# Phase 1 reordering across the Scalar, Vector and Tensor engines: pad spreading, normalisation, the high/low split and finer waits around the projection matmuls

A Trainium2 kernel in raw Bass, reviewed for correctness before it was run.

## The reference

~~~python
import numpy as np
import jax
import jax.numpy as jnp
def _softmax(x, axis=-1):
    return jax.nn.softmax(x, axis=axis)
def _gelu(x):
    return jax.nn.gelu(x, approximate=True)
def _silu(x):
    return jax.nn.silu(x)
def _sigmoid(x):
    return jax.nn.sigmoid(x)
def _layernorm(x, axis=-1, eps=1e-05):
    m = jnp.mean(x, axis=axis, keepdims=True)
    v = jnp.var(x, axis=axis, keepdims=True)
    return (x - m) / jnp.sqrt(v + eps)
def _scatter_add(tgt, idx, src, axis=0):
    return tgt.at[idx].add(src)
def _segment_sum(src, seg, n):
    return jax.ops.segment_sum(src, seg, n)
kernel_name = 'mk_adaln_d1_jaxref_r2_1b9895'
def setup_inputs(seed: int=0):
    np.random.seed(seed)
    _w = jnp.asarray
    def _L0_attn_setup():
        import jax, jax.numpy as jnp
        import numpy as np
        B, T, C, H = (2, 512, 512, 16)
        D = C // H
        EPS = 1e-06
        key = jax.random.key(seed)
        k1, k2, k3, k4, k5 = jax.random.split(key, 5)
        s = 0.02
        return {'x': jax.random.normal(k1, (B, T, C), dtype=jnp.float32), 'w_qkv': jax.random.normal(k2, (3 * C, C), dtype=jnp.float32) * s, 'b_qkv': jax.random.normal(k3, (3 * C,), dtype=jnp.float32) * s, 'w_out': jax.random.normal(k4, (C, C), dtype=jnp.float32) * s, 'b_out': jax.random.normal(k5, (C,), dtype=jnp.float32) * s}
    _L0_attn_in = _L0_attn_setup()
    def _L0_ffn_setup():
        import jax, jax.numpy as jnp
        import numpy as np
        DIM = 512
        HIDDEN = 1536
        SCALE = 1.0 / 127.0
        def _dequant(w_int, dtype):
            return w_int.astype(dtype) * jnp.asarray(SCALE, dtype)
        key = jax.random.key(seed)
        k_x, k_g, k_u, k_d = jax.random.split(key, 4)
        x = jax.random.normal(k_x, (4, 1024, DIM), dtype=jnp.float32)
        w_gate = jax.random.randint(k_g, (HIDDEN, DIM), -127, 128, dtype=jnp.int32)
        w_up = jax.random.randint(k_u, (HIDDEN, DIM), -127, 128, dtype=jnp.int32)
        w_down = jax.random.randint(k_d, (DIM, HIDDEN), -127, 128, dtype=jnp.int32)
        return {'x': x, 'w_gate': w_gate, 'w_up': w_up, 'w_down': w_down}
    _L0_ffn_in = _L0_ffn_setup()
    _L0_c = _w((lambda *s: np.random.randn(*s).astype(np.float32) * 0.05)(1, 512))
    _L0_wmod = _w((lambda *s: np.random.randn(*s).astype(np.float32) * 0.05)(512, 6 * 512) * 512 ** (-0.5))
    _d = {'L0_attn_x': _L0_attn_in['x'], 'L0_attn_w_qkv': _L0_attn_in['w_qkv'], 'L0_attn_b_qkv': _L0_attn_in['b_qkv'], 'L0_attn_w_out': _L0_attn_in['w_out'], 'L0_attn_b_out': _L0_attn_in['b_out'], 'L0_ffn_w_gate': _L0_ffn_in['w_gate'], 'L0_ffn_w_up': _L0_ffn_in['w_up'], 'L0_ffn_w_down': _L0_ffn_in['w_down'], 'L0_c': _L0_c, 'L0_wmod': _L0_wmod}
    _x0 = _d['L0_attn_x']
    _d['L0_attn_x'] = jax.random.normal(jax.random.fold_in(jax.random.key(seed), 1), (1, 8192, 512), dtype=_x0.dtype)
    del _x0
    return _d
def reference(L0_attn_x, L0_attn_w_qkv, L0_attn_b_qkv, L0_attn_w_out, L0_attn_b_out, L0_ffn_w_gate, L0_ffn_w_up, L0_ffn_w_down, L0_c, L0_wmod):
    def _L0_attn_ref(x, w_qkv, b_qkv, w_out, b_out):
        import jax, jax.numpy as jnp
        import numpy as np
        B, T, C, H = (2, 512, 512, 16)
        D = C // H
        EPS = 1e-06
        b, t, c = x.shape
        qkv = x @ w_qkv.T + b_qkv
        q, k, v = jnp.split(qkv, 3, axis=-1)
        def to_heads(u):
            return u.reshape(b, t, H, D).transpose(0, 2, 1, 3).astype(jnp.float32)
        q, k, v = (to_heads(q), to_heads(k), to_heads(v))
        q_prime = jax.nn.elu(q) + 1.0
        k_prime = jax.nn.elu(k) + 1.0
        kv_cumsum = jnp.cumsum(jnp.einsum('bhtd,bhte->bhtde', k_prime, v), axis=2)
        context = jnp.einsum('bhtd,bhtde->bhte', q_prime, kv_cumsum)
        norm = jnp.einsum('bhtd,bhtd->bht', q_prime, jnp.cumsum(k_prime, axis=2))
        out = context / (norm[..., None] + EPS)
        out = out.astype(x.dtype).transpose(0, 2, 1, 3).reshape(b, t, c)
        return out @ w_out.T + b_out
    def _L0_ffn_ref(x, w_gate, w_up, w_down):
        import jax, jax.numpy as jnp
        import numpy as np
        DIM = 512
        HIDDEN = 1536
        SCALE = 1.0 / 127.0
        def _dequant(w_int, dtype):
            return w_int.astype(dtype) * jnp.asarray(SCALE, dtype)
        wg = _dequant(w_gate, x.dtype)
        wu = _dequant(w_up, x.dtype)
        wd = _dequant(w_down, x.dtype)
        gate = jnp.einsum('bsd,hd->bsh', x, wg)
        up = jnp.einsum('bsd,hd->bsh', x, wu)
        h = jax.nn.silu(gate) * up
        return jnp.einsum('bsh,dh->bsd', h, wd)
    x = L0_attn_x
    mod = (_silu(L0_c) @ L0_wmod).reshape(L0_c.shape[0], 6, 1, -1)
    sa, ca, ga, sb, cb, gb = (mod[:, 0], mod[:, 1], mod[:, 2], mod[:, 3], mod[:, 4], mod[:, 5])
    ga = (2 * (ga >= 0) - 1) * jnp.maximum(jnp.abs(ga), 0.25)
    gb = (2 * (gb >= 0) - 1) * jnp.maximum(jnp.abs(gb), 0.25)
    h = _layernorm(x, axis=-1) * (1 + ca) + sa
    x = x + ga * _L0_attn_ref(h, L0_attn_w_qkv, L0_attn_b_qkv, L0_attn_w_out, L0_attn_b_out)
    h = _layernorm(x, axis=-1) * (1 + cb) + sb
    x = x + gb * _L0_ffn_ref(h, L0_ffn_w_gate, L0_ffn_w_up, L0_ffn_w_down)
    return x
_drawn_inputs = setup_inputs
def setup_inputs(seed=0):
    import zlib
    import numpy as np
    out = dict(_drawn_inputs(seed))
    spreads = {}
    factors = {'L0_attn_w_qkv': 8.0, 'L0_attn_b_qkv': 8.0, 'L0_attn_w_out': 8.0, 'L0_attn_b_out': 8.0}
    for name, (base, spread) in spreads.items():
        noise = np.random.default_rng([zlib.crc32(name.encode()), seed]).standard_normal(out[name].shape)
        drawn = base * np.exp(spread * noise) if base else spread * noise
        out[name] = jnp.asarray(drawn.astype(out[name].dtype))
    for name, factor in factors.items():
        out[name] = (out[name] * factor).astype(out[name].dtype)
    return out
~~~

## The kernel before

This version passed the check below.

Parts that the change does not touch are left out, as marked.

~~~python
from contextlib import ExitStack
import concourse.bass as bass
from concourse import mybir
F32 = mybir.dt.float32
F32R = mybir.dt.float32r
I32 = mybir.dt.int32
ALU = mybir.AluOpType
ACT = mybir.ActivationFunctionType
P = 128
HD = 32
HG = P // HD
HV = HD + 1
LN_EPS = 1e-5
ATTN_EPS = 1e-6
W_SCALE = 1.0 / 127.0
W_HELD = 4096.0
AX = mybir.AxisListType.X
def adaln_block(nc, x, wqkv_t, b_qk, b_v, wout_t, b_out, w_ffn, c_in, wmod_t, out):
    T, C = x.shape
    F = w_ffn.shape[0] // 3 // C
    wg_t, wu_t = (w_ffn[i * C * F:(i + 1) * C * F].rearrange("(k p n) -> p k n", p=P, n=F) for i in (0, 1))
    wd_t = w_ffn[2 * C * F:3 * C * F].rearrange("(k p n) -> p k n", p=P, n=C)
    KC = C // P
    KF = F // P
    H = C // HD
    GV = HG * HV
    CH = P
    TB = 2 * CH
    NB = T // TB
    NT = 4
    FB = NT * P
    NF = T // FB
    assert NB % 2 == 0 and NB >= 6 and NF % 2 == 0 and KC == 4 and KF % 2 == 0
    MID = 1
    SCORE_ORDER = (2, 3, 0, 1)
    TURN_AT = KF - 4
    turn_bank = (6, 7, 4, 5)
    NP = 3 * C * F // (NB * P)
# ... lines 39 to 41 left out
    x1_dram = nc.dram_tensor("x1_dram", (T, C), F32, kind="Internal").ap()
    x1_chunks = x1_dram.rearrange("(n p) c -> n p c", p=P)
    x1_blocks = x1_dram.rearrange("(n t p) c -> n p t c", p=P, t=NT)
    gates_dram = nc.dram_tensor("gates_dram", (2, C), F32, kind="Internal").ap()
    out_blocks = out.rearrange("(n t p) c -> n p t c", p=P, t=NT)
    with ExitStack() as ctx:
        def sem(name):
            return ctx.enter_context(nc.semaphore(name))
# ... lines 50 to 86 left out
        qpad_l = at("qpad_l", (P, KC, HG, CH), F32R, stage_at + (KC * F + KC * HG * CH) * 4)
        assert KC * F == KC * 3 * C and HG * CH == C
        phase1_at = top[0]
        xb = sb("xb", (P, 2, 2, C), F32)
# ... lines 91 to 146 left out
        bank = [ctx.enter_context(nc.psum_tensor(f"bank{b}", (P, 512), F32)) for b in range(8)]
# ... lines 148 to 184 left out
        hh_ready = sem("hh_ready")
        hl_ready = sem("hl_ready")
        qk_done = sem("qk_done")
        qk_read = sem("qk_read")
        elu_parts = sem("elu_parts")
        qk_ready = sem("qk_ready")
        k_turned = sem("k_turned")
        k_rows_ready = sem("k_rows_ready")
# ... lines 193 to 196 left out
        pad_l_ready = sem("pad_l_ready")
        scores_done = sem("scores_done")
        masked_ready = sem("masked_ready")
        context_done = sem("context_done")
# ... lines 201 to 206 left out
        ctx_h_ready = sem("ctx_h_ready")
        ctx_l_ready = sem("ctx_l_ready")
        out_done = sem("out_done")
        xres_loaded = [sem("xres_loaded0"), sem("xres_loaded1")]
# ... lines 211 to 256 left out
        def _(sp):
# ... lines 258 to 260 left out
            BY_TILE, BY_ROW = "(k p) c -> p k c", "(p k) c -> p k c"
# ... lines 262 to 287 left out
            def store_x1(chunk, c):
                sp.wait_ge(x1_ready, chunk + 1)
                sp.dma_start(x1_chunks[chunk], xres[:, c]).then_inc(x1_stored[c], 16)
            def step(i, half, parity, first, has_x, has_proj):
                if not first:
                    sp.wait_ge(piece_read, 2 * i)
                sp.dma_start(piece[:], w_pieces[i]).then_inc(piece_loaded, 16)
                if has_x:
                    sp.wait_ge(xn_ready, 2 * i + 2)
                    sp.dma_start(xb[:, parity], x_blocks[i + 2]).then_inc(x_loaded[parity], 16)
                if not has_proj:
                    sp.wait_ge(xn_ready, 2 * NB)
                    sp.dma_start(x1b[0][:], x1_blocks[0]).then_inc(x1_loaded[0], 16)
# ... lines 301 to 333 left out
        def _(pool):
# ... lines 335 to 351 left out
            def residual(chunk, loads, c):
                pool.wait_ge(xres_loaded[c], 16 * loads)
                if isinstance(chunk, int) and chunk == 0:
                    pool.wait_ge(gab_ready, 1)
                pool.tensor_tensor(xres[:, c], xres[:, c], gab_rows[:], ALU.add).then_inc(xres_ready, 1)
# ... lines 357 to 367 left out
            scale_wmod(4)
            def step(i, half, parity, first, has_x, has_proj):
                if not has_proj:
                    pool.wait_ge(v_done, 2 * NB)
                    pool.dma_start(wu[:], wu_t).then_inc(wu_loaded, 16)
# ... lines 373 to 375 left out
                residual(2 * i, i + 1, 0)
                if has_x:
                    rstd_of(i + 2)
                residual(2 * i + 1, i + 1, 1)
# ... lines 380 to 400 left out
        def _(act):
            act.wait_ge(c_loaded, 16)
            act.activation(silu_rows[:], products[:], ACT.Silu).then_inc(silu_ready, 1)
            def turn_in(m, banks=ring):
                for u in range(2):
                    act.wait_ge(x_turned, 2 * m + u + 1)
                    if u == 0:
                        act.wait_ge(hl_ready, 2 * m)
                    for q in range(2):
                        k = 2 * u + q
# ... lines 411 to 421 left out
            def elu(n, g, b):
                act.wait_ge(qk_done, 4 * n + g + 1)
                if g >= 2:
                    act.wait_ge(qk_ready, 4 * n + g - 1)
                for s in range(2):
                    act.activation(e_part[:, g % 2, s], ring[b][:, s * TB:(s + 1) * TB], ACT.Relu,
# ... lines 428 to 430 left out
                                          bias=bqk_cols[:, s * KC + g:s * KC + g + 1])
                last.then_inc(qk_read, 1)
                act.wait_ge(qk_read, 4 * n + g + 1)
                act.activation(e_part[:, g % 2], e_part[:, g % 2], ACT.Exp, scale=-1.0).then_inc(elu_parts, 1)
            def k_in(n, u, from_bank, parity):
                act.wait_ge(k_turned, 2 * n + u + 1)
                act.activation(k_rows[:, parity, :, 2 * u:2 * u + 2, :],
                               from_bank[:, :].rearrange("p (g c d) -> p c g d", g=2, c=2), ACT.Copy)\
                   .then_inc(k_rows_ready, 1)
            def spread_high(chunk, parity, c):
                for j in range(HG):
                    rows = slice(HD * j, HD * (j + 1))
                    act.activation(qpad_h[rows, :, j], qk[rows, parity, :, 0, c * CH:(c + 1) * CH], ACT.Copy)
                act.activation(k_h[:], qk[:, parity, :, 1, c * CH:(c + 1) * CH], ACT.Copy).then_inc(pad_h_ready, 1)
            def ctx_split(chunk, c, b):
                act.wait_ge(ctx_turned, chunk + 1)
                act.activation(ctx_h[:, c], ring[b][:, :].rearrange("p (k t) -> p k t", k=KC), ACT.Copy)\
                   .then_inc(ctx_h_ready, 1)
            def wqkv_high(k):
                act.wait_ge(wqkv_loaded[k], 16)
                act.activation(wqkv_h[:, k], stage_w[:, k], ACT.Copy).then_inc(wqkv_h_ready, 1)
            wqkv_high(0)
            act.wait_ge(cols_ready, 1)
            turn_in_first()
            for k in range(1, KC):
                wqkv_high(k)
            act.wait_ge(bias_cols_loaded, 16)
            act.wait_ge(neg_ready, 1)
            for g in range(3):
                elu(0, g, g % 2)
            k_in(0, 0, bank[0], 0)
            elu(0, 3, 1)
            turn_in(1, bank[2:4])
            act.wait_ge(pads_cleared, 1)
            act.wait_ge(qk_ready, 4)
            spread_high(0, 0, 0)
            k_in(0, 1, bank[1], 0)
            act.wait_ge(wout_scaled, 1)
            act.activation(wout_h[:], stage_m2[:, 2], ACT.Copy).then_inc(wout_h_ready, 1)
            def sum_wmod():
                for s, cols in ((3, mod_cols[:, 2 * KC:3 * KC]), (4, mod_cols[:, 3 * KC:4 * KC]), (5, gates[:, 1])):
                    act.wait_ge(wmod_scaled, s - 2)
                    for k in range(KC):
                        act.activation(stage_m2[:, s - 3, k], stage_m2[:, s - 3, k], ACT.Copy,
                                       accum_out=cols[:, k:k + 1]).then_inc(wmod_summed, 1)
            def step(i, half, parity, first, has_x, has_proj):
                if not first:
                    ctx_split(2 * i - 1, 1, 0)
                if has_proj:
                    elu(i + 1, 0, 1)
                act.wait_ge(scores_done, 8 * i + 4)
                spread_high(2 * i + 1, parity, 1)
                if has_proj:
                    elu(i + 1, 1, 0)
                    elu(i + 1, 2, 1)
                    elu(i + 1, 3, 0)
                    k_in(i + 1, 0, ring[0], 1 - parity)
                if first:
                    sum_wmod()
                ctx_split(2 * i, 0, 1)
                if has_proj:
                    k_in(i + 1, 1, ring[0], 1 - parity)
                    act.wait_ge(scores_done, 8 * i + 8)
                    act.wait_ge(qk_ready, 4 * i + 8)
                    spread_high(2 * i + 2, 1 - parity, 0)
                if has_x:
                    turn_in(i + 2)
            phase1_blocks(act, step)
            ctx_split(2 * NB - 1, 1, 0)
            def f_turn_in(b, pair):
                for k in (2 * pair, 2 * pair + 1):
                    act.wait_ge(f_turned, KC * b + k + 1)
                    if not (isinstance(b, int) and b == 0 and k < 2):
                        act.wait_ge(f_l, KC * b + k - 1)
                    act.activation(gf[:, k % 2], bank[turn_bank[k]][:], ACT.Identity,
                                   bias=mod_cols[:, 2 * KC + k:2 * KC + k + 1],
                                   scale=mod_cols[:, 3 * KC + k:3 * KC + k + 1]).then_inc(f_mod, 1)
            def silu(b, k):
                act.wait_ge(gu_done, KF * b + k + 1)
                if not (isinstance(b, int) and b == 0 and k < 2):
                    act.wait_ge(hid_ready, KF * b + k - 1)
                act.activation(sil[:, k % 2], bank[4 + 2 * (k % 2)][:], ACT.Silu, scale=W_SCALE)\
                   .then_inc(sil_ready, 1)
            def hid_split(b, k):
                act.wait_ge(hid_ready, KF * b + k + 1)
                if not (isinstance(b, int) and b == 0 and k < 4):
                    act.wait_ge(down_k, KF * b + k - 3)
                act.activation(hid_h[:, k % 4], hid[:, k % 2], ACT.Copy).then_inc(hid_h_ready, 1)
            f_turn_in(0, 0)
            f_turn_in(0, 1)
            def fstep(b, half, parity, first, has_next):
                silu(b, 0)
                for k in range(KF):
                    if k == TURN_AT and has_next:
                        f_turn_in(b + 1, 0)
                        f_turn_in(b + 1, 1)
                    if k + 1 < KF:
                        silu(b, k + 1)
                    hid_split(b, k)
            phase2_blocks(act, fstep)
        @block.vector
        def _(dve):
            def normalise(m, loads, parity):
                dve.wait_ge(x_loaded[parity], 16 * loads)
                for t in range(2):
                    dve.bn_stats(bn[:, t], xb[:, parity, t]).then_inc(bn_done, 1)
                dve.wait_ge(bn_done, 2 * m + 2)
                dve.memset(wait_pad[:], 0.0)
                for t in range(2):
                    dve.bn_aggr(mean_var[:, t], bn[:, t]).then_inc(stats_ready, 1)
            def normalise2(m, parity):
                dve.wait_ge(rstd_ready, m + 1)
                if not (isinstance(m, int) and m == 0):
                    dve.wait_ge(x_turned, 2 * m)
                for t in range(2):
                    dve.tensor_scalar(xn[:, t], xb[:, parity, t], mean_var[:, t, 0:1], rstd[:, t:t + 1],
                                      ALU.subtract, ALU.mult).then_inc(xn_ready, 1)
            def split_h(m):
                if not (isinstance(m, int) and m == 0):
                    dve.wait_ge(v_done, 2 * m)
                for u in range(2):
                    k = slice(2 * u, 2 * u + 2)
                    dve.wait_ge(hf_ready, 4 * m + 2 * u + 2)
                    dve.tensor_copy(hh[:, k], hf[:, k]).then_inc(hh_ready, 1)
                    dve.wait_ge(hh_ready, 2 * m + u + 1)
                    dve.tensor_tensor(hl[:, k], hf[:, k], hh[:, k].bitcast(F32), ALU.subtract).then_inc(hl_ready, 1)
            def elu_sum(n, g, parity):
                dve.wait_ge(elu_parts, 4 * n + g + 1)
                dve.tensor_tensor(qk[:, parity, g], e_part[:, g % 2], r_part[:, g % 2], ALU.add)\
                   .then_inc(qk_ready, 1)
            def values(n, c, parity, b):
                dve.wait_ge(v_done, 2 * n + c + 1)
# ... lines 563 to 565 left out
            def mask_scores(chunk, places):
                for n in places:
                    g = SCORE_ORDER[n]
                    dve.wait_ge(scores_done, 4 * chunk + n + 1)
                    dve.tensor_tensor(masked[:, g], bank[g][:, :].rearrange("p (j t) -> p j t", j=HG),
                                      causal[:].unsqueeze(1).broadcast_to((P, HG, CH)), ALU.mult)\
                       .then_inc(masked_ready, 1)
            def spread_low(chunk, parity, c):
                dve.wait_ge(pad_h_ready, chunk + 1)
                for j in range(HG):
# ... lines 576 to 580 left out
            def context(chunk):
# ... lines 582 to 589 left out
                dve.wait_ge(rden_ready, chunk + 1)
                if not (isinstance(chunk, int) and chunk == 0):
                    dve.wait_ge(ctx_turned, chunk)
                for u in range(2):
# ... lines 594 to 605 left out
            def ctx_low(chunk, c, b):
                dve.wait_ge(ctx_h_ready, chunk + 1)
                dve.tensor_tensor(ctx_l[:, c], ring[b][:, :].rearrange("p (k t) -> p k t", k=KC),
                                  ctx_h[:, c].bitcast(F32), ALU.subtract).then_inc(ctx_l_ready, 1)
            def add_residual(chunk, c, b):
                dve.wait_ge(out_done, chunk + 1)
# ... lines 612 to 635 left out
            def f_normalise(b, parity):
                dve.wait_ge(f_rstd, b + 1)
                if isinstance(b, int) and b == 0:
                    dve.wait_ge(v_done, 2 * NB)
                else:
# ... lines 641 to 672 left out
            modulate(0, lambda k: stage_m[:, 0, k], mod_cols[:, 0:KC])
            normalise2(0, 0)
            modulate(1, lambda k: stage_m[:, 1, k], mod_cols[:, KC:2 * KC])
            dve.tensor_scalar(mod_cols[:, KC:2 * KC], mod_cols[:, KC:2 * KC], 1.0, None, ALU.add)\
               .then_inc(cols_ready, 1)
            wqkv_low(0)
            split_h(0)
            dve.memset(qpad_l[:].bitcast(F32), 0.0)
            wqkv_low(2)
            wqkv_low(3)
            dve.wait_ge(bias_cols_loaded, 16)
            dve.tensor_scalar(neg_bqk_cols[:], bqk_cols[:], -1.0, None, ALU.mult).then_inc(neg_ready, 1)
            normalise(1, 1, 1)
            normalise2(1, 1)
            modulate(2, lambda k: stage_m[:, 0, k], gates[:, 0])
            gate(0).then_inc(gates_ready, 1)
            elu_sum(0, 0, 0)
            dve.memset(qpad_h[:].bitcast(F32), 0.0).then_inc(pads_cleared, 1)
            elu_sum(0, 1, 0)
            elu_sum(0, 2, 0)
            dve.wait_ge(state_zeroed, 1)
            mask_state()
            elu_sum(0, 3, 0)
            spread_low(0, 0, 0)
            dve.wait_ge(bias_rows_loaded, 32)
            values(0, 0, 0, 0)
            values(0, 1, 0, 1)
            dve.wait_ge(gates_loaded, 16)
            dve.wait_ge(wout_loaded, 16)
            dve.tensor_tensor(stage_m2[:, 2], stage_m2[:, 2], ga_rows.unsqueeze(1).broadcast_to((P, KC, C)), ALU.mult)\
               .then_inc(wout_scaled, 1)
            dve.tensor_tensor(gab_rows[:], gab_rows[:], ga_rows, ALU.mult).then_inc(gab_ready, 1)
            split_h(1)
            dve.wait_ge(wout_h_ready, 1)
            dve.tensor_tensor(wout_l[:], stage_m2[:, 2], wout_h[:].bitcast(F32), ALU.subtract).then_inc(wout_ready, 1)
            def finish_modulation():
                dve.wait_ge(wmod_summed, 3 * KC)
                link(dve.tensor_scalar(mod_cols[:, 3 * KC:4 * KC], mod_cols[:, 3 * KC:4 * KC], 1.0, None, ALU.add))
                link(gate(1))
                dve.tensor_scalar(gates[:, 1], gates[:, 1], W_SCALE, W_SCALE, ALU.mult, ALU.mult)\
                   .then_inc(gates_ready, 1)
            def step(i, half, parity, first, has_x, has_proj):
                other = 1 - parity
                mask_scores(2 * i, (0, 1, 2))
                if not first:
                    ctx_low(2 * i - 1, 1, 0)
                mask_scores(2 * i, (3,))
                if has_proj:
                    elu_sum(i + 1, 0, other)
                spread_low(2 * i + 1, parity, 1)
                if has_proj:
                    elu_sum(i + 1, 1, other)
                if has_x:
                    normalise(i + 2, half + 2, parity)
                if not has_proj:
                    f_stats_of(0, 1, 0)
                piece_range(i)
                if not has_proj:
                    weights_held()
                if has_proj:
                    elu_sum(i + 1, 2, other)
                context(2 * i)
                if has_proj:
                    elu_sum(i + 1, 3, other)
                dve.wait_ge(state_done, 2 * i + 1)
                mask_state()
                if not first:
                    add_residual(2 * i - 1, 1, 1)
                mask_scores(2 * i + 1, (0, 1, 2, 3))
                if has_proj:
                    values(i + 1, 0, other, 1)
                    values(i + 1, 1, other, 0)
                ctx_low(2 * i, 0, 1)
                if has_proj:
                    spread_low(2 * i + 2, other, 0)
                if has_x:
                    normalise2(i + 2, parity)
                add_residual(2 * i, 0, 1)
                context(2 * i + 1)
                if first:
                    finish_modulation()
                if not has_proj:
                    f_normalise(0, 0)
                dve.wait_ge(state_done, 2 * i + 2)
                mask_state()
                if has_x:
                    split_h(i + 2)
            phase1_blocks(dve, step)
            ctx_low(2 * NB - 1, 1, 0)
            add_residual(2 * NB - 1, 1, 1)
            dve.wait_ge(count_done, 1)
            dve.tensor_copy(count[0:1, :], bank[3][0:1, 0:1]).then_inc(count_ready, 1)
            def f_split(b, parity, pair):
                high, low = g_hl[parity]
                if not (isinstance(b, int) and b < 2):
                    dve.wait_ge(gu_done, KF * (b - 1))
                for k in (2 * pair, 2 * pair + 1):
                    dve.wait_ge(f_mod, KC * b + k + 1)
                    dve.tensor_copy(high[:, k], gf[:, k % 2]).then_inc(f_h, 1)
                    dve.wait_ge(f_h, KC * b + k + 1)
                    dve.tensor_tensor(low[:, k], gf[:, k % 2], high[:, k].bitcast(F32), ALU.subtract)\
                       .then_inc(f_l, 1)
            def hidden(b, k):
                dve.wait_ge(sil_ready, KF * b + k + 1)
                if not (isinstance(b, int) and b == 0 and k < 2):
                    dve.wait_ge(hid_l_ready, KF * b + k - 1)
                dve.tensor_tensor(hid[:, k % 2], bank[5 + 2 * (k % 2)][:], sil[:, k % 2], ALU.mult)\
                   .then_inc(hid_ready, 1)
            def hid_low(b, k):
                dve.wait_ge(hid_h_ready, KF * b + k + 1)
                dve.tensor_tensor(hid_l[:, k % 4], hid[:, k % 2], hid_h[:, k % 4].bitcast(F32), ALU.subtract)\
                   .then_inc(hid_l_ready, 1)
            def scale_down(b):
                dve.wait_ge(down_k, KF * b + KF)
                if not (isinstance(b, int) and b == 0):
                    dve.wait_ge(y_stored, 16 * b)
                for t in range(NT):
                    dve.tensor_tensor(y[:, t], bank[t][:], gb_rows[:], ALU.mult).then_inc(scaled, 1)
            def add_x1(b, parity):
                for t in range(NT):
                    dve.wait_ge(scaled, NT * b + t + 1)
                    dve.tensor_tensor(y[:, t], y[:, t], x1b[parity][:, t], ALU.add).then_inc(y_ready, 1)
            f_split(0, 0, 0)
            f_split(0, 0, 1)
            def fstep(b, half, parity, first, has_next):
                other = 1 - parity
                hidden(b, 0)
                for k in range(KF):
                    if k == TURN_AT and has_next:
                        f_split(b + 1, other, 0)
                        f_split(b + 1, other, 1)
                    if k + 1 < KF:
                        hidden(b, k + 1)
                    hid_low(b, k)
                    if k == 0 and not first:
                        scale_down(b - 1)
                    if k == 1 and not first:
                        add_x1(b - 1, other)
                    if k == TURN_AT - 3 and has_next:
                        f_stats_of(b + 1, half + parity + 1, other)
                    if k == TURN_AT - 2 and has_next:
                        f_normalise(b + 1, other)
            phase2_blocks(dve, fstep)
            scale_down(NF - 1)
            add_x1(NF - 1, 1)
        @block.tensor
        def _(pe):
# ... lines 820 to 841 left out
            def turn_k(n, u, to_bank, parity):
                pe.wait_ge(qk_ready, 4 * n + 2 * u + 2)
                for q in range(2):
                    for c in range(2):
# ... lines 846 to 848 left out
            def scores(chunk, places):
                for n in places:
                    g = SCORE_ORDER[n]
                    if n == 0:
                        pe.wait_ge(pad_l_ready, chunk + 1)
                    if n == 2 and not (isinstance(chunk, int) and chunk == 0):
                        pe.wait_ge(ctx_ready, chunk)
                    for q in range(3):
                        last = pe.matmul(bank[g][:], (k_h, k_h, k_l)[q][:, g],
                                         (qpad_h, qpad_l, qpad_h)[q][:, g].rearrange("p j t -> p (j t)"),
                                         start=(q == 0), stop=(q == 2))
                    last.then_inc(scores_done, 1)
            def from_state(chunk, parity, c):
                pe.wait_ge(masked_ready, 4 * chunk + 4)
# ... lines 863 to 877 left out
                                     v_rows[:, parity, c, g * GV:(g + 1) * GV], start=False, stop=True,
                                     skip_group_check=True)
                last.then_inc(state_done, 1)
            def turn_ctx(chunk, b):
                pe.wait_ge(ctx_ready, chunk + 1)
                for k in range(KC):
                    last = pe.transpose(ring[b][:, k * P:(k + 1) * P], ctx_rows[:, k * P:(k + 1) * P], ident[:])
                last.then_inc(ctx_turned, 1)
            def out_matmul(c, d, b):
                k, q = d // 3, d % 3
                last = pe.matmul(ring[b][:, :], (ctx_h, ctx_l, ctx_h)[q][:, c, k], (wout_h, wout_h, wout_l)[q][:, k],
                                 start=(d == 0), stop=(d == 11))
                if d == 11:
                    last.then_inc(out_done, 1)
            pe.wait_ge(consts_ready, 2)
            for u in range(2):
                last = pe.matmul(state_bank[u][:, 0:2 * GV], masked[:, 0, 0],
                                 masked[:, 0].rearrange("p j t -> p (j t)")[:, 0:2 * GV], start=True, stop=True)
            last.then_inc(state_zeroed, 1)
            pe.wait_ge(xn_ready, 2)
            turn_x(0, 0)
            turn_x(0, 1)
            pe.wait_ge(hl_ready, 2)
            pe.wait_ge(hf_ready, 4)
            for g in range(4):
                if g >= 2:
                    pe.wait_ge(qk_read, g - 1)
                for d in range(24):
                    if g == 0 and d < 12 and d % 3 == 0:
                        k = d // 3
                        if k == MID:
                            pe.wait_ge(wqkv_mid_ready, 1)
                        else:
                            pe.wait_ge(wqkv_ready, k + (k < MID))
                    qk_matmul(g, d, g % 2)
                if g == 2:
                    turn_k(0, 0, bank[0], 0)
                    pe.wait_ge(xn_ready, 4)
                    for u in range(2):
                        turn_x(1, u, bank[2:4])
            for c in range(2):
                pe.wait_ge(qk_read, 3 + c)
                for d in range(12):
                    v_matmul(c, d, c)
                if c == 0:
                    turn_k(0, 1, bank[1], 0)
            pe.wait_ge(k_rows_ready, 2)
            pe.wait_ge(hf_ready, 8)
            def step(i, half, parity, first, has_x, has_proj):
                n, other = i + 1, 1 - parity
                scores(2 * i, (0, 1))
                if not first:
                    if has_proj:
                        pe.wait_ge(hf_ready, 4 * n + 2)
                    else:
                        pe.wait_ge(k_rows_ready, 2 * i + 2)
                    turn_ctx(2 * i - 1, 0)
                scores(2 * i, (2, 3))
                if has_proj:
                    pe.wait_ge(hl_ready, 2 * n + 2)
                    for d in range(24):
                        qk_matmul(0, d, 1)
                    if not first:
                        pe.wait_ge(ctx_l_ready, 2 * i)
                    for d in range(24):
                        qk_matmul(1, d, 0)
                from_state(2 * i, parity, 0)
                if has_proj:
                    pe.wait_ge(qk_read, 4 * n + 1)
                pe.wait_ge(v_ready, 2 * i + 1)
                for h in range(H):
                    context_matmul(2 * i, parity, 0, h)
                    if has_proj:
                        for d in range(h * 24 // H, (h + 1) * 24 // H):
                            qk_matmul(2, d, 1)
                if has_proj:
                    pe.wait_ge(qk_read, 4 * n + 2)
                    for d in range(24):
                        qk_matmul(3, d, 0)
                pe.wait_ge(k_rows_ready, 2 * i + 2)
                add_to_state(parity, 0)
                if not first:
                    pe.wait_ge(ctx_l_ready, 2 * i)
                    if has_proj:
                        pe.wait_ge(qk_read, 4 * n + 3)
                    else:
                        pe.wait_ge(x1_ready, 2 * i - 1)
                    for d in range(12):
                        out_matmul(1, d, 1)
                if has_proj:
                    pe.wait_ge(qk_read, 4 * n + 4)
                    turn_k(n, 0, ring[0], other)
                scores(2 * i + 1, (0, 1, 2, 3))
                if has_proj:
                    if first:
                        pe.wait_ge(qk_read, 4 * n + 3)
                    else:
                        pe.wait_ge(x1_ready, 2 * i)
                    for d in range(12):
                        v_matmul(0, d, 1)
                    pe.wait_ge(k_rows_ready, 2 * n + 1)
                    for d in range(12):
                        v_matmul(1, d, 0)
                    pe.wait_ge(v_ready, 2 * n + 1)
                elif not first:
                    pe.wait_ge(x1_ready, 2 * i)
                turn_ctx(2 * i, 1)
                from_state(2 * i + 1, parity, 1)
                if has_proj:
                    pe.wait_ge(v_ready, 2 * n + 2)
                    turn_k(n, 1, ring[0], other)
                pe.wait_ge(v_ready, 2 * i + 2)
                pe.wait_ge(ctx_l_ready, 2 * i + 1)
                if first:
                    pe.wait_ge(wout_ready, 1)
                for h in range(H):
                    context_matmul(2 * i + 1, parity, 1, h)
                    for d in range(h * 12 // H, (h + 1) * 12 // H):
                        out_matmul(0, d, 1)
                add_to_state(parity, 1)
                if has_x:
                    pe.wait_ge(xn_ready, 2 * i + 6)
                    pe.wait_ge(k_rows_ready, 2 * n + 2)
                    turn_x(i + 2, 0)
                    pe.wait_ge(x1_ready, 2 * i + 1)
                    turn_x(i + 2, 1)
            phase1_blocks(pe, step)
            turn_ctx(2 * NB - 1, 0)
            pe.wait_ge(ctx_l_ready, 2 * NB)
            pe.wait_ge(x1_ready, 2 * NB - 1)
            for d in range(12):
                out_matmul(1, d, 1)
            pe.wait_ge(held_ready, 1)
            pe.matmul(bank[3][0:1, 0:1], w_held[:, 2:3], ones_row[:, 0:1], start=True, stop=True).then_inc(count_done, 1)
            def f_turn(b, pair):
                for k in (2 * pair, 2 * pair + 1):
                    for t in range(NT):
                        last = pe.transpose(bank[turn_bank[k]][:, t * P:(t + 1) * P], x1n[:, t, k * P:(k + 1) * P],
                                            ident[:])
                    last.then_inc(f_turned, 1)
            pe.wait_ge(f_norm, NT)
            pe.wait_ge(x1_ready, 2 * NB)
            pe.wait_ge(state_ready, 2 * NB + 1)
            f_turn(0, 0)
            f_turn(0, 1)
            pe.wait_ge(wg_loaded, 16)
            pe.wait_ge(wu_loaded, 16)
            def ffn_products(weights, halves):
                w_gate, w_up, w_down = weights
                def gate_up(b, kf, parity):
                    for s, w in ((0, w_gate), (1, w_up)):
                        for k in range(KC):
                            for half in range(2):
                                last = pe.matmul(bank[4 + 2 * (kf % 2) + s][:], w[:, k, kf * P:(kf + 1) * P],
                                                 halves(g_hl[parity][half][:, k]), start=(k == 0 and half == 0),
                                                 stop=(k == KC - 1 and half == 1))
                    last.then_inc(gu_done, 1)
                def down(b, kf):
                    pe.wait_ge(hid_l_ready, KF * b + kf + 1)
                    for t in range(NT):
                        for half, hid_x in ((0, hid_h), (1, hid_l)):
                            last = pe.matmul(bank[t][:], halves(hid_x[:, kf % 4, t * P:(t + 1) * P]), w_down[:, kf],
                                             start=(kf == 0 and half == 0), stop=(kf == KF - 1 and half == 1))
                    last.then_inc(down_k, 1)
                def fstep(b, half, parity, first, has_next):
                    pe.wait_ge(f_l, KC * b + KC)
                    for kf in range(KF):
                        if kf == TURN_AT + 1 and has_next:
                            pe.wait_ge(f_norm, NT * b + 2 * NT)
                            pe.wait_ge(hid_ready, KF * b + kf - 1)
                            f_turn(b + 1, 0)
                            down(b, kf - 2)
                            pe.wait_ge(hid_ready, KF * b + kf)
                            f_turn(b + 1, 1)
                            pe.wait_ge(f_mod, KC * b + KC + 2)
                        elif kf == TURN_AT + 2 and has_next:
                            pe.wait_ge(f_mod, KC * b + KC + 4)
                        elif not (first and kf < 2):
                            pe.wait_ge(hid_ready, KF * b + kf - 1)
                        gate_up(b, kf, parity)
                        if kf < 2 and not first:
                            down(b - 1, KF - 2 + kf)
                        if kf == 2:
                            if first:
                                pe.wait_ge(wd_loaded, 16)
                            else:
                                pe.wait_ge(scaled, NT * b)
                        if kf >= 2 and not (kf == TURN_AT + 1 and has_next):
                            down(b, kf - 2)
                phase2_blocks(pe, fstep)
# ... lines 1068 to 1076 left out
_IN_ORDER = ("x", "wqkv_t", "b_qk", "b_v", "wout_t", "b_out", "w_ffn", "c_in", "wmod_t")
def kernel(**inputs):
# ... lines 1079 to 1084 left out
    C = x.shape[2]
# ... lines 1086 to 1099 left out
    for name in _IN_ORDER:
        a = _np.ascontiguousarray(laid[name])
        arrays[f"in_{name}"] = a
        args.append(nc.dram_tensor(f"in_{name}", a.shape, _mybir.dt.from_np(a.dtype), kind="ExternalInput").ap())
    out = nc.dram_tensor("out_x", laid["x"].shape, _mybir.dt.float32, kind="ExternalOutput").ap()
# ... lines 1105 to 1108 left out
~~~

## The change

The change shortens stalls in the attention loop. On ACT and DVE, `spread_high`/`spread_low` for the next block move ahead of work that waits on the context transpose. `normalise2` moves between the two `values` calls, and `split_h` moves ahead of the last `mask_state`. On PE, the first projection group starts once the first half of `hh`/`hl` exists, and the wait on `ctx_l_ready` comes after two context matmuls, with the output matmuls spread over heads 1 to 12.

~~~diff
--- before.py
+++ after.py
@@ -486,14 +486,15 @@
                     elu(i + 1, 3, 0)
                     k_in(i + 1, 0, ring[0], 1 - parity)
                 if first:
                     sum_wmod()
-                ctx_split(2 * i, 0, 1)
-                if has_proj:
-                    k_in(i + 1, 1, ring[0], 1 - parity)
+                if has_proj:
                     act.wait_ge(scores_done, 8 * i + 8)
                     act.wait_ge(qk_ready, 4 * i + 8)
                     spread_high(2 * i + 2, 1 - parity, 0)
+                ctx_split(2 * i, 0, 1)
+                if has_proj:
+                    k_in(i + 1, 1, ring[0], 1 - parity)
                 if has_x:
                     turn_in(i + 2)
             phase1_blocks(act, step)
             ctx_split(2 * NB - 1, 1, 0)
@@ -739,25 +740,25 @@
                 if not first:
                     add_residual(2 * i - 1, 1, 1)
                 mask_scores(2 * i + 1, (0, 1, 2, 3))
                 if has_proj:
+                    spread_low(2 * i + 2, other, 0)
                     values(i + 1, 0, other, 1)
+                if has_x:
+                    normalise2(i + 2, parity)
+                if has_proj:
                     values(i + 1, 1, other, 0)
                 ctx_low(2 * i, 0, 1)
-                if has_proj:
-                    spread_low(2 * i + 2, other, 0)
-                if has_x:
-                    normalise2(i + 2, parity)
                 add_residual(2 * i, 0, 1)
                 context(2 * i + 1)
                 if first:
                     finish_modulation()
                 if not has_proj:
                     f_normalise(0, 0)
+                if has_x:
+                    split_h(i + 2)
                 dve.wait_ge(state_done, 2 * i + 2)
                 mask_state()
-                if has_x:
-                    split_h(i + 2)
             phase1_blocks(dve, step)
             ctx_low(2 * NB - 1, 1, 0)
             add_residual(2 * NB - 1, 1, 1)
             dve.wait_ge(count_done, 1)
@@ -933,10 +934,11 @@
                         pe.wait_ge(k_rows_ready, 2 * i + 2)
                     turn_ctx(2 * i - 1, 0)
                 scores(2 * i, (2, 3))
                 if has_proj:
-                    pe.wait_ge(hl_ready, 2 * n + 2)
                     for d in range(24):
+                        if d in (0, 6):
+                            pe.wait_ge(hl_ready, 2 * n + 1 + d // 6)
                         qk_matmul(0, d, 1)
                     if not first:
                         pe.wait_ge(ctx_l_ready, 2 * i)
                     for d in range(24):
@@ -986,15 +988,16 @@
                 if has_proj:
                     pe.wait_ge(v_ready, 2 * n + 2)
                     turn_k(n, 1, ring[0], other)
                 pe.wait_ge(v_ready, 2 * i + 2)
-                pe.wait_ge(ctx_l_ready, 2 * i + 1)
                 if first:
                     pe.wait_ge(wout_ready, 1)
                 for h in range(H):
                     context_matmul(2 * i + 1, parity, 1, h)
-                    for d in range(h * 12 // H, (h + 1) * 12 // H):
-                        out_matmul(0, d, 1)
+                    if h == 1:
+                        pe.wait_ge(ctx_l_ready, 2 * i + 1)
+                    if h >= 1 and h <= 12:
+                        out_matmul(0, h - 1, 1)
                 add_to_state(parity, 1)
                 if has_x:
                     pe.wait_ge(xn_ready, 2 * i + 6)
                     pe.wait_ge(k_rows_ready, 2 * n + 2)
~~~

## The check

The check is the build for the chip, then a run in the instruction-level simulator with its race detector on. The run must end, and the outputs must be finite and agree with the reference within bounds. The ways it can end:

A. it passes
B. a data race: two accesses to the same memory (SBUF, PSUM or DRAM) that nothing orders, a PSUM bank conflict among them
C. a semaphore race: a wait that different increments can meet, or an increment or clear that is not ordered with a wait and can change what the wait sees
D. deadlock or hang: instructions wait on each other for ever, whether the build finds the cycle, the simulator stops, or the run times out
E. NaN or inf turns up in an output or on the way
F. wrong values: finite, but they differ from the reference by more than the check allows
G. a read of memory that was never written or still holds another tile's data, or an access out of bounds
H. the build refuses the kernel: no space, an operand or instruction that the hardware rules do not allow, or a check of the builder such as low-precision accumulation
I. the chip stops the program with an error

## The review, before the run

**Pads.** The moved `spread_high(2i+2)` keeps `scores_done, 8 * i + 8` and `qk_ready, 4 * i + 8`. The last readers of `qpad_h` and `k_h`, `scores(2i+1)`, are therefore done. `spread_low(2i+2)` waits on `pad_h_ready` = 2i+3, which carries the same order to `qpad_l` and `k_l`. Safe.

**Deadlock.**
- DVE now needs `pad_h_ready` before `values(n, 0)`. ACT raises it before `ctx_split(2i)`, after `k_in(n, 0)` and `elu(n, 3)`. PE feeds those before any wait on `v_ready` 2n+1.
- `normalise2(i+2)` needs `rstd_ready` from Pool and `x_turned` 2i+4. The latter comes from `turn_x(i+1, 1)` of the previous step.
- `split_h(i+2)` needs `hf_ready`, fed by `turn_x(i+2)`, which PE issues after `add_to_state(parity, 1)`. Its wait on `x1_ready` 2i+1 is met by `add_residual(2i)`, earlier on DVE.
- The next `from_state` needs the `mask_state` that now follows `split_h`, but nothing `split_h` waits for needs it.
- In the first step `sum_wmod` now also delays `values(1, ·)`. No visible Pool or SP wait that `sum_wmod` needs depends on those values. No cycle found.

**Output matmuls.** Heads 1 to 12 give d = 0 to 11, twelve in all, with `out_done` at d = 11. `ctx_l_ready` 2i+1 is still awaited before the d = 0 write into `ring[1]`. Head 0 touches only the context accumulator. Safe.

**Other buffers.** `k_rows`, `v_rows`, `masked`, `ctx_h`, `xn` and `qk[parity]` keep their orders through PE program order or unchanged waits.

**First projection group: data.** `qk_matmul(0, d, 1)` takes k = d//3 for d < 12, as the prologue shows. So d = 0..5 read `hh`/`hl` for k = 0, 1, covered by `hl_ready` 2n+1. From d = 6, 2n+2 covers k = 2, 3. The operands are right.

**First projection group: destination.** This place deserves the least trust. The matmuls write `ring[1]`.
- Its previous contents, for i ≥ 1, are the second half of the transposed block n, written by `turn_x(n, 1)` at the end of the previous step.
- The waits there show the mapping. `k_rows_ready` frees `ring[0]` for half 0, `x1_ready` frees `ring[1]` for half 1, and `turn_ctx(2i-1, 0)` needs only `hf_ready, 4 * n + 2` for `ring[0]`.
- The reader of `ring[1]` is ACT's `turn_in(n)` at k = 2, 3, which raises `hf_ready` to 4n+3 and 4n+4.

The old `hl_ready, 2 * n + 2` covered this. `split_h` at u = 1 waits for `hf_ready` 4n+4, so both ACT reads had finished. The new 2n+1 comes from u = 0, which waits only for 4n+2.

Take i = 1, n = 2. PE passes at `hl_ready` 5, which proves `hf_ready` ≥ 10. The ACT reads of `ring[1]` raise it to 11 and 12. The first matmul, presumably `start`ing a group, may overwrite the bank under those reads.

PE's other waits on the way do not help. `pad_l_ready` 2i+1 and `ctx_ready` 2i come from DVE work ahead of `split_h(n)`, and `hf_ready` 4n+2 stops at the first half. `ctx_l_ready` 2i is awaited only before group 1, which is too late. Step 0 is safe from these ACT reads, because block 1 was turned in `bank[2:4]` and the prologue waits for `hf_ready` 8.

Timing probably hides it: PE runs scores first, and DVE needs two passes over half a block while ACT needs two shorter ones. Values may well come out right, but no semaphore orders the pair. The Trainium skill's PSUM page also makes a TensorE write beside a ScalarE read in one bank and quadrant a collision. A hidden wait inside `qk_matmul` could close it, but the old call site shows no need for one.

**Numerics.** Same products and, within each accumulator, the same order.

Chances: A 0.13, B 0.78, C 0.02, D 0.03, E 0.005, F 0.02, G 0.005, H 0.005, I 0.005.
Forecast: B.

## The result

The version failed with a data race.

~~~text
PsumBankConflict: PSUM bank conflict (core 0): PE WRITE(bank7) and the earlier Activation READ(bank7) both use PSUM bank 7, partitions 0-31, and nothing orders them: the earlier instruction is Activation instruction #90 and engine PE is only synchronized with Activation instructions through #88. Two engines may not access one 2048-byte PSUM bank within the same 32-partition quadrant at the same time, reads included and whether or not their bytes overlap (here partitions 0-127 on Activation and 0-127 on PE): the bank is one single-ported RAM per partition and the hardware does not arbitrate. On trn2 the NEFF runs to completion and NRT reports TRAINIUM_NC_ERROR_TYPE_PSUM_COLLISION (NRT_EXEC_COMPLETED_WITH_ERR, code 1004), a colliding read can return corrupted data and a colliding Activation or DVE write is mostly dropped; measured for every pairing of a PE write, an Activation read or write and a DVE read or write in one block, clean across quadrants and across banks. Order the two with a semaphore wait, or put them on different banks. (neuron-cc's scheduler fences such pairs, in a pass concourse does not run; Tile serializes the accesses to each PSUM bank.)
Prior Instruction I-647 : ACT Activation out=[dt.float32@hf_76_set+768:[[1024, 128], [1, 256]]] in=[dt.float32@bank7_set+256:[[512, 128], [1, 256]], dt.float32@mod_cols_50_set+3:[[16, 128], [1, 1]], dt.float32@mod_cols_50_set+7:[[16, 128], [1, 1]], 0] func=ActivationFunctionType.Identity  update:S[hf_ready]++1
Current Instruction I-3229 :  PE Matmult wait:S[hl_ready]>=R[PE_tmp_3226] out=[dt.float32@bank7_set:[[512, 128], [1, 256]]] in=[dt.float32r@hh_77_set:[[1024, 128], [1, 256]], dt.float32r@wqkv_h_59_set:[[6144, 128], [1, 128]]] start_tensor_calc=True stop_tensor_calc=False tile_size=(128, 128) tile_position=(0, 0) 
~~~

## The repair

A later version passed the same check. Against the failing version:

~~~diff
--- before.py
+++ after.py
@@ -929,18 +929,19 @@
                 scores(2 * i, (0, 1))
                 if not first:
                     if has_proj:
                         pe.wait_ge(hf_ready, 4 * n + 2)
                     else:
                         pe.wait_ge(k_rows_ready, 2 * i + 2)
                     turn_ctx(2 * i - 1, 0)
                 scores(2 * i, (2, 3))
                 if has_proj:
+                    pe.wait_ge(hf_ready, 4 * n + 4)
                     for d in range(24):
                         if d in (0, 6):
                             pe.wait_ge(hl_ready, 2 * n + 1 + d // 6)
                         qk_matmul(0, d, 1)
                     if not first:
                         pe.wait_ge(ctx_l_ready, 2 * i)
                     for d in range(24):
                         qk_matmul(1, d, 0)
                 from_state(2 * i, parity, 0)
~~~

## Why

**The fault.** The change replaced one PE wait, `pe.wait_ge(hl_ready, 2 * n + 2)`, with a finer one inside the loop: `if d in (0, 6): pe.wait_ge(hl_ready, 2 * n + 1 + d // 6)`. For the operands this is right, since d = 0..5 read only k = 0 and 1 of `hh` and `hl`. The old wait also protected the destination bank, and the new one no longer does.

**The bank.** `qk_matmul(0, d, 1)` writes `ring[1]`, which the message shows as bank 7. Before that, `turn_x(n, 1)` at the end of the previous step put the second half of transposed block n there. ACT's `turn_in(n)` reads it for k = 2 and 3.

The prior instruction in the message is the k = 3 read. It takes `bank7+256`, writes `hf+768` (3 × 256), uses `mod_cols` columns 3 and 7, and raises `hf_ready`.

**The arithmetic.** In `split_h(n)`, round u waits for `hf_ready` at 4n + 2u + 2.
- `hl_ready` at 2n + 2 implies `hf_ready` at 4n + 4, so all four ACT reads are done.
- `hl_ready` at 2n + 1 implies only 4n + 2, so the reads for k = 2 and 3 may still be running.

**Which trip.** Taking four activations each for `turn_in_first` and `turn_in`, and five per `elu` (parts of these are left out), ACT issues 41 before the steps. They are 1 silu, 4 `wqkv_high`, 4, 20 for `elu`, 4, 5 for `spread_high`, 2 `k_in` and 1 `wout_h`.

The first step then issues 5 + 5 + 15 + 1 + 12 + 5 + 1 + 1 = 45, which makes 86, before `turn_in(2)`. Its four reads are therefore #87 to #90.

So #90 is k = 3 of block 2, and "only synchronized with Activation instructions through #88" is `hf_ready` at 10, that is k = 1. The matmul is then the first of step i = 1, n = 2, which waits for `hl_ready` at 5. It is printed with a wait on `hl_ready` and `start_tensor_calc=True`.

PE's earlier waits in that step do not cover the gap. `pad_l_ready` and `ctx_ready` come from DVE work placed before `split_h(2)`. `hf_ready, 4 * n + 2` is again 10. `ctx_l_ready` is awaited only before group 1.

**Bytes.** The reported pair touches different columns: the matmul writes 256 from the bank's start, and the read takes the next 256. The checker objects because one bank and quadrant are shared. By the same count #89, the k = 2 read, is also unordered. If it takes the first 256 columns, the matmul writes the very bytes it reads.

**The repair.** The one added line, `pe.wait_ge(hf_ready, 4 * n + 4)`, stands before the first matmul. For n = 2 it asks for 12, which the k = 3 read raises. Both reads of the bank are then finished before PE writes it. This is a cure, not a silencing: it states the dependency itself. It asks for less than the old wait: PE can start d = 0 to 5 before DVE has split the second half, for which it waits at d = 6.

Every other part of the change stays in the version that passed: the moved `spread_high`, `spread_low`, `normalise2` and `split_h`, the later `ctx_l_ready` wait, and the spread of `out_matmul`. None of it caused this failure.

**Not settled.** The run shows missing order. It does not show whether the two accesses overlapped in time or whether any value went wrong.

## On a chip

It could do harm: the PSUM page of the Trainium skill says a TensorE write that meets a ScalarE read in one bank and quadrant raises `PSUM_COLLISION`, ends with status 1004 and mostly gives the reader wrong data, even at disjoint columns. Whether the two would meet in time on a chip is not shown; nothing in the failing code prevents it.

## The review in hindsight

The review named the fault and the letter. The deciding step was to ask of the loosened wait not only which operands it guards but what still lives in the destination: "The old `hl_ready, 2 * n + 2` covered this."

It then worked through i = 1, n = 2 and reached `hf_ready` ≥ 10 against the needed 11 and 12. The tool's "#88" and "#90" fit that count. It also closed the side routes (`pad_l_ready`, `ctx_ready`, the `hf_ready` wait, `ctx_l_ready`) and set step 0 aside because of `bank[2:4]`.

It rightly did not let likely timing decide, since what it had shown was that no semaphore orders the pair. Its doubt about a hidden wait inside `qk_matmul` was fair, because that body is left out. No flaw that bears on the result shows. One small omission: under Output matmuls it names only head 0, though head 1's `context_matmul` also runs before the moved `ctx_l_ready` wait.

## What to carry to other kernels

When a wait is split or lowered so that work can start on partial input, list everything the old value implied, including who still reads the destination bank. A wait on an operand may be the only thing that holds back a write over that bank's earlier contents. If so, the write still has to be ordered after every such reader, as the repair does here with ACT's `hf_ready`. Check by PSUM bank and quadrant, not by column.
